# A change to a kernel

A Trainium2 kernel in raw Bass. Each change is traced through the code before it is run; then its result is given, and at the end why.

## The inputs

From the reference program:

~~~python
kernel_name = 'mk_gnn_resnorm_d1_gnn_r8_41c574'
_drawn_inputs = setup_inputs
def setup_inputs(seed: int=0):
    np.random.seed(seed)
    _w = jnp.asarray
    def _rec_inputs():
        import jax
        import jax.numpy as jnp
        _gk = jax.random.key(seed)
        x = -0.0003713 + 1 * jax.random.normal(jax.random.fold_in(_gk, 1), (6250, 128), jnp.float32)
        _s = jax.random.randint(jax.random.fold_in(_gk, 2), (50000,), 0, 6250, jnp.int32)
        _d = jax.random.randint(jax.random.fold_in(_gk, 3), (50000,), 0, 6250, jnp.int32)
        _loop = jnp.arange(6250, dtype=jnp.int32)
        src = jnp.concatenate([_s, _d, _loop])
        dst = jnp.concatenate([_d, _s, _loop])
        _o = jnp.argsort(dst, stable=True)
        src = src[_o]
        dst = dst[_o]
        edge_attr_128 = 9.41057e-06 + 1 * jax.random.normal(jax.random.fold_in(_gk, 12), (106250, 128), jnp.float32)
        return (x, src, dst, edge_attr_128)
    x, src, dst, edge_attr_128 = _rec_inputs()
    def _L0_gnn_setup():
        import jax, jax.numpy as jnp
        import numpy as np
        N_NODES = 12500
        N_EDGES = 200000
        D_NODE = 128
        D_EDGE = 128
        D_GLOB = 16
        D_HID = 256
        N_GRAPHS = 64
        key = jax.random.key(seed)
        ks = jax.random.split(key, 8)
        x = jax.random.normal(ks[0], (N_NODES, D_NODE), dtype=jnp.float32)
        edge_index = jax.random.randint(ks[1], (2, N_EDGES), 0, N_NODES, dtype=jnp.int64)
        edge_attr = jax.random.normal(ks[2], (N_EDGES, D_EDGE), dtype=jnp.float32)
        u = jax.random.normal(ks[3], (N_GRAPHS, D_GLOB), dtype=jnp.float32)
        batch = jnp.sort(jax.random.randint(ks[4], (N_NODES,), 0, N_GRAPHS, dtype=jnp.int64))
        d_in = D_NODE + D_EDGE + D_GLOB
        W1 = jax.random.normal(ks[5], (d_in, D_HID), dtype=jnp.float32) / np.sqrt(d_in)
        b1 = jnp.zeros((D_HID,), dtype=jnp.float32)
        W2 = jax.random.normal(ks[6], (D_HID, D_NODE), dtype=jnp.float32) / np.sqrt(D_HID)
        b2 = jnp.zeros((D_NODE,), dtype=jnp.float32)
        return {'x': x, 'edge_index': edge_index, 'edge_attr': edge_attr, 'u': u, 'batch': batch, 'W1': W1, 'b1': b1, 'W2': W2, 'b2': b2}
    _L0_gnn_all = _L0_gnn_setup()
    _L0_gnn_in = {k: v for k, v in _L0_gnn_all.items() if k in ('u', 'W1', 'b1', 'W2', 'b2')}
    del _L0_gnn_all
    return {'x': x, 'src': src, 'dst': dst, 'edge_attr_128': edge_attr_128, 'L0_gnn_u': _L0_gnn_in['u'], 'L0_gnn_W1': _L0_gnn_in['W1'], 'L0_gnn_b1': _L0_gnn_in['b1'], 'L0_gnn_W2': _L0_gnn_in['W2'], 'L0_gnn_b2': _L0_gnn_in['b2']}
def setup_inputs(seed=0):
    import zlib
    import numpy as np
    out = dict(_drawn_inputs(seed))
    spreads = {'L0_gnn_b1': (0.0, 0.31), 'L0_gnn_b2': (0.0, 0.1)}
    factors = {}
    for name, (base, spread) in spreads.items():
        noise = np.random.default_rng([zlib.crc32(name.encode()), seed]).standard_normal(out[name].shape)
        drawn = base * np.exp(spread * noise) if base else spread * noise
        out[name] = jnp.asarray(drawn.astype(out[name].dtype))
    for name, factor in factors.items():
        out[name] = (out[name] * factor).astype(out[name].dtype)
    return out
~~~

## The kernel

This version passes the check below. Parts that the changes do not touch are left out, as marked.

~~~python
from contextlib import ExitStack
import concourse.bass as bass
from concourse import mybir
ALU = mybir.AluOpType
ACT = mybir.ActivationFunctionType
AX_X = mybir.AxisListType.X
F32 = mybir.dt.float32
# ... lines 8 to 19 stand in the diff
BUFFERS = 5
AHEAD = 5
IT = 6
BASE_PITCH = 8
BLOCK = 512
# ... lines 25 to 35 stand in the diff
    n_edges = edges.shape[0]
    d_glob = u.shape[1]
    hid = w1.shape[1]
    m_chunks = hid // P
    assert d == P and hid % P == 0 and w1.shape[0] == 2 * d + d_glob
# ... lines 41 to 51 stand in the diff
    late0 = n_big * BLOCK
    half = BLOCK // 2
    odd0 = late0 + 3 * half
# ... lines 55 to 60 left out
    n_pieces = len(pieces)
    A, B, C_, ODD, E, END = range(n_big, n_pieces)
    LAST = n_big - 1
    x_slot = [sum(p[2] for p in pieces[:n]) for n in range(n_pieces)]
    x_slots = sum(p[2] for p in pieces)
# ... lines 66 to 72 stand in the diff
    hidden_step = [batch_first.index(c) for c in complete_at]
    out_step = [min(h + 1, n_batch) for h in hidden_step]
    y_step = out_step
    moments_step = [o + (n < LAST) for n, o in enumerate(out_step)]
# ... lines 77 to 83 stand in the diff
                   + list(zip(LATE_TURN_STEP, late_parts)))
    x_order = [n for _, part in turns for n in part]
    turned_at = {part[0]: k for k, (_, part) in enumerate(turns)}
    x_load_at = {1: 0} | {complete_at[n - 1]: n for n in range(1, n_big)}
    hidden_x_step = [max(h - 1, turns[turned_at[n]][0] + 1) for n, h in enumerate(hidden_step[:n_big])]
    last_x_step = hidden_x_step[LAST]
    gen_steps = n_edges // (GEN_TILES * P)
    gen_rest = n_edges - gen_steps * GEN_TILES * P
# ... lines 92 to 96 left out
    with ExitStack() as ctx:
        def sb(name, shape, dt=F32):
            return ctx.enter_context(nc.sbuf_tensor(name, shape, dt))
        def psum(name, shape):
            return ctx.enter_context(nc.psum_tensor(name, shape, F32))
        def sem(name):
            return ctx.enter_context(nc.semaphore(name))
        edge_ring = sb("edge_ring", [P, SLOTS, TILES, d])
        onehot = sb("onehot", [P, BUFFERS, PAIR * TILES, WIN])
        sums = sb("sums", [P, 2, PAIR, d])
        agg_t = sb("agg_t", [P, agg_cols])
        dst_rows = sb("dst_rows", [P, C, EDGES_WIN], I32)
        local_rows = sb("local_rows", [P, C, EDGES_WIN])
        local_t = sb("local_t", [P, n_grp * TILES])
        base_rows = -(-n_grp // IT)
        base_row = sb("base_row", [1, base_rows * IT], I32)
        bases = sb("bases", [1, base_rows * BASE_PITCH], I32)
# ... lines 114 to 121 stand in the diff
        late_base = sb("late_base", [P, len(least_at)])
        row_no = sb("row_no", [P, 1])
        viol = sb("viol", [P, 6, C])
        extreme = sb("extreme", [P, 2, C])
# ... lines 126 to 128 left out
        iota = sb("iota", [P, BLOCK])
        ident = sb("ident", [P, P])
        w1_x = sb("w1_x", [P, hid])
# ... lines 132 to 134 left out
        b1_col = sb("b1_col", [P, m_chunks])
        bias = sb("bias", [P, m_chunks])
        w2_sb = sb("w2_sb", [P, m_chunks, d])
        b2_rows = sb("b2_rows", [P, d])
        half_b2 = sb("half_b2", [P, d])
# ... lines 140 to 146 stand in the diff
        stats = sb("stats", [P, x_slots, 6])
        mean_var = sb("mean_var", [P, x_slots, 2])
        eps_col = sb("eps_col", [P, 1])
        std = sb("std", [P, x_slots])
        rstd = sb("rstd", [P, x_slots])
# ... lines 152 to 160 stand in the diff
        def rows(n, buffer):
            _, p, j = pieces[n]
            return buffer[0:p, x_slot[n]:x_slot[n] + j]
        def hidden_bank(n, m):
# ... lines 165 to 172 stand in the diff
            return slice(node0 - late0, node0 - late0 + p * j)
        def part_cols(k):
            return slice(late_cols(late_parts[k][0]).start, late_cols(late_parts[k][-1]).stop)
        def hidden_out(n, m):
            _, p, j = pieces[n]
# ... lines 178 to 184 stand in the diff
        weights_landed = sem("weights_landed")
        edges_landed = [sem(f"edges_landed{i}") for i in range(SLOTS)]
        x_landed = [sem(f"x_landed{k}") for k in range(len(turns))]
        consts_ready = sem("consts_ready")
# ... lines 189 to 200 left out
        group_summed = sem("group_summed")
        batch_copied = sem("batch_copied")
# ... lines 203 to 206 left out
        rel_t_ready = sem("rel_t_ready")
# ... lines 208 to 211 left out
        x_t_ready = sem("x_t_ready")
        late_x_summed = sem("late_x_summed")
        late_x_kept = sem("late_x_kept")
        late_added = sem("late_added")
        hidden_summed = sem("hidden_summed")
# ... lines 217 to 232 left out
        gen_added = sem("gen_added")
# ... lines 234 to 246 left out
        gen_normalized = sem("gen_normalized")
# ... lines 248 to 253 stand in the diff
        assert per_bank * len(turned_to) >= TILES
        WORST_STEP = out_step[1] - 2
        CHECK0 = WORST_STEP - 4
        assert out_step[0] < WORST_STEP and CHECK0 >= 0
        n_stores = 2 + (n_pieces - n_big) + 1
        block = ctx.enter_context(nc.Block())
        @block.sync
        def _(sp):
            dst_full = dst[0:full_grp * EDGES_GRP].rearrange("(g c e) -> g c e", c=C, e=EDGES_WIN)
            sp.dma_start(dst_rows[0:pad0], dst_full[0:pad0]).then_inc(dst_landed, 16)
            def load_group(g):
                slot = g % SLOTS
# ... lines 266 to 288 stand in the diff
                node0, p, j = pieces[n]
# ... lines 290 to 313 left out
            def store(n0, n1):
                node0, p, j = pieces[n0]
                nodes = sum(pieces[n][1] * pieces[n][2] for n in range(n0, n1))
                src = x_all[0:p, x_slot[n0]:x_slot[n0] + (n1 - n0) * j].rearrange("p (n j) f -> p n (j f)", j=j)
                to = out[node0:node0 + nodes, :].rearrange("(n p j) f -> p n (j f)", p=p, j=j)
# ... lines 319 to 367 left out
        def _(pool):
# ... lines 369 to 372 left out
            nc.gpsimd.iota(iota[:], [[1, BLOCK]], base=0, channel_multiplier=0,
                           allow_small_or_imprecise_dtypes=True).then_inc(consts_ready, 1)
            nc.gpsimd.memset(ident[:], 0.0).then_inc(consts_ready, 1)
            pool.wait_ge(consts_ready, 2)
            nc.gpsimd.affine_select(out=ident[:], in_=ident[:], compare_op=ALU.not_equal, fill=1.0, base=0,
                                    pattern=[[-1, P]], channel_multiplier=1).then_inc(consts_ready, 1)
            nc.gpsimd.memset(to_window[:], 1.0).then_inc(pool_step, 1)
            pool.wait_ge(pool_step, 1)
            nc.gpsimd.affine_select(out=to_window[:], in_=to_window[:], compare_op=ALU.is_ge, fill=0.0, base=0,
                                    pattern=[[1, P]], channel_multiplier=-WIN).then_inc(pool_step, 1)
# ... lines 383 to 388 stand in the diff
                pool.wait_ge(x_turned, k + 1)
                for n in turns[k][1]:
                    _, p, j = pieces[n]
                    xn = rows(n, x_all)
                    nc.gpsimd.tensor_tensor(xn, xn, half_b2[0:p].unsqueeze(1).broadcast_to([p, j, d]),
                                            ALU.add).then_inc(xb_ready, 1)
            def scale_rows(n):
                _, p, j = pieces[n]
                pool.wait_ge(rstd_ready, n + 1)
                for slot in range(x_slot[n], x_slot[n] + j):
                    last = nc.gpsimd.tensor_scalar(x_all[0:p, slot], x_all[0:p, slot], mean_var[0:p, slot, 0:1],
                                                   rstd[0:p, slot:slot + 1], ALU.subtract, ALU.mult)
                last.then_inc(late_normalized, 1)
# ... lines 402 to 409 left out
        def _(act):
# ... lines 411 to 424 left out
            for to, src in loads:
                act.dma_start(to, src, allow_slow_non_contiguous=True).then_inc(weights_landed, 16)
            lt = local_t[:].rearrange("p (g t) -> p t g", t=TILES)
            t0 = 0
# ... lines 429 to 446 stand in the diff
                if 2 <= part[0] < n_big:
                    act.wait_ge(hidden_summed, m_chunks * (part[0] - 1))
                at = 0
                for n in part:
                    _, p, j = pieces[n]
                    to = x_t[:, n % 2] if n < n_big else x_t_late[:, late_cols(n)]
                    last = nc.scalar.copy(to.rearrange("f (p j) -> f j p", j=j),
# ... lines 454 to 474 stand in the diff
            def root(n):
                _, p, _ = pieces[n]
                act.wait_ge(moments_ready, n + 1)
                nc.scalar.activation(rows(n, std), rows(n, mean_var)[:, :, 1], ACT.Sqrt,
                                     bias=eps_col[0:p]).then_inc(std_ready, 1)
            for b in range(n_batch):
# ... lines 481 to 484 left out
                if b == 1:
                    act.wait_ge(bias_summed, 1)
                    for m in range(m_chunks):
                        last = nc.scalar.activation(bias[:, m:m + 1], out_ps[:, m:m + 1], ACT.Identity,
                                                    bias=b1_col[:, m:m + 1])
                    last.then_inc(bias_ready, 1)
                    act.wait_ge(bias_ready, 1)
                for n in range(LAST):
                    if root_step[n] == b:
                        root(n)
# ... lines 495 to 512 stand in the diff
                act.wait_ge(gen_start, 1)
                def gen_piece(n, p):
                    act.wait_ge(gen_x_turned, n + 1)
                    nc.scalar.copy(x_t[:, 0, 0:p], xt_ps[:, 0:p]).then_inc(gen_x_t_ready, 1)
                    for m in range(m_chunks):
                        act.wait_ge(gen_hidden_summed, m_chunks * n + m + 1)
# ... lines 519 to 527 left out
        def _(dve):
# ... lines 529 to 534 left out
            for n, (g, least) in enumerate(least_at):
                last = nc.vector.tensor_scalar(late_base[:, n:n + 1], row_no[:], g - 0.5, float(least),
                                               ALU.is_gt, ALU.mult)
            last.then_inc(pad_set, 1)
# ... lines 539 to 545 left out
            nc.vector.tensor_copy(base_f[0:n_grp], dst_rows[0:n_grp, :, 0]).then_inc(prep, 1)
            dve.wait_ge(prep, PREP_BASE_F)
            nc.vector.tensor_scalar(rel[0:n_grp], base_f[0:n_grp], base_f[0:n_grp, 0:1], None,
                                    ALU.subtract).then_inc(rel_ready, 1)
            nc.vector.tensor_tensor(local_rows[0:n_grp], dst_rows[0:n_grp],
# ... lines 551 to 569 stand in the diff
                if b >= BUFFERS:
                    dve.wait_ge(batch_turned, b - BUFFERS + 1)
                if k == 1:
                    nc.vector.tensor_scalar(place[:, b % BUFFERS, 0], iota[:, 0:SPAN], rel_cols[:, g:g + 1], None,
                                            ALU.is_equal).then_inc(place_ready, 1)
                else:
                    cols = iota[:, 0:SPAN].unsqueeze(1).broadcast_to([P, k, SPAN])
                    at = rel_cols[:, g:g + k].unsqueeze(2).broadcast_to([P, k, SPAN])
                    nc.vector.tensor_tensor(place[:, b % BUFFERS, 0:k], cols, at, ALU.is_equal).then_inc(place_ready, 1)
# ... lines 579 to 586 left out
            def add_batch(b):
                for i, g in enumerate(groups(b)):
# ... lines 589 to 594 left out
                    to = agg_t[:, bass.ds(loaded["bases"][g % IT], SPAN)]
                    nc.vector.tensor_tensor(to, to, turn_ps[:, i * SPAN:(i + 1) * SPAN],
                                            ALU.add).then_inc(group_added, 1)
            def norm_step(n, step):
                _, p, j = pieces[n]
                y_n, stats_n, moments_n = rows(n, x_all), rows(n, stats), rows(n, mean_var)
                std_n, rstd_n = rows(n, std), rows(n, rstd)
                if step == 0:
                    dve.wait_ge(out_summed, n + 1)
                    dve.wait_ge(xb_ready, x_order.index(n) + 1)
                    y_flat = y_n.rearrange("p j f -> p (j f)")
                    nc.vector.scalar_tensor_tensor(
                        out=y_flat, in0=y_flat, scalar=2.0, in1=out_bank(n)[0:p, 0:j * d],
                        op0=ALU.mult, op1=ALU.add).then_inc(y_ready, 1)
                elif step == 1:
                    dve.wait_ge(y_ready, n + 1)
                    for jj in range(j):
                        last = nc.vector.bn_stats(stats_n[:, jj], y_n[:, jj])
                    last.then_inc(stats_ready, 1)
                elif step == 2:
                    dve.wait_ge(stats_ready, n + 1)
                    for jj in range(j):
                        last = nc.vector.bn_aggr(moments_n[:, jj], stats_n[:, jj])
                    last.then_inc(moments_ready, 1)
                elif step == 3:
                    dve.wait_ge(std_ready, n + 1)
                    nc.vector.reciprocal(rstd_n, std_n).then_inc(rstd_ready, 1)
                elif step == 4:
                    dve.wait_ge(rstd_ready, n + 1)
                    for jj in range(j):
                        last = nc.vector.tensor_scalar(y_n[:, jj], y_n[:, jj], moments_n[:, jj, 0:1],
                                                       rstd_n[:, jj:jj + 1], ALU.subtract, ALU.mult)
                    last.then_inc(normalized, 1)
# ... lines 628 to 634 stand in the diff
            def check(step):
                if step == 0:
                    nc.vector.tensor_reduce(extreme[0:n_grp, 0], local_rows[0:n_grp], AX_X, ALU.max)
                elif step == 1:
                    nc.vector.tensor_reduce(extreme[0:n_grp, 1], local_rows[0:n_grp], AX_X, ALU.min).then_inc(prep, 1)
                elif step == 2:
# ... lines 641 to 649 left out
                    nc.vector.tensor_scalar(viol[0:n_grp, 5], rel[0:n_grp], -1.0, None, ALU.mult).then_inc(prep, 1)
# ... lines 651 to 664 left out
            dve.wait_ge(agg_zeroed, 1)
# ... lines 666 to 672 stand in the diff
                for m in range(made_by[b - 1] if b > 0 else 2, made_by[b]):
                    make_onehot(m)
                    make_place(m - 1)
                if b == n_batch - AHEAD - 1:
                    make_place(n_batch - 1)
                if CHECK0 <= b < CHECK0 + 3:
                    check(b - CHECK0)
                for n in range(END):
                    if y_step[n] == b:
                        norm_step(n, 0)
                    if moments_step[n] == b:
                        norm_step(n, 1)
                        norm_step(n, 2)
                    if scale_step[n] == b:
# ... lines 687 to 696 stand in the diff
                nc.vector.memset(agg_t[:], 0.0).then_inc(gen_zeroed, 1)
                dve.wait_ge(gen_zeroed, 1)
                def gen_match(tiles, tile_rows, t0, rel_count, tiles_before, adds_before):
# ... lines 700 to 705 left out
                    nc.vector.tensor_scalar(gen_rel[0:tile_rows, t0:t0 + tiles], gen_rel[0:tile_rows, t0:t0 + tiles],
                                            -float(BLOCK), None, ALU.add).then_inc(gen_rel_ready, 1)
                    dve.wait_ge(gen_rel_ready, rel_count)
# ... lines 709 to 715 stand in the diff
                dve.wait_ge(gen_rel_ready, 1)
                for nb in range(gen_blocks):
                    nc.vector.tensor_scalar(gen_onehot[0:gen_rest, 0], iota[0:gen_rest],
                                            gen_rel[0:gen_rest, GEN_TILES:], None,
                                            ALU.is_equal).then_inc(gen_onehot_ready, 1)
                    dve.wait_ge(gen_tile_used, nb + 1)
                    nc.vector.tensor_scalar(gen_rel[0:gen_rest, GEN_TILES:], gen_rel[0:gen_rest, GEN_TILES:],
                                            -float(BLOCK), None, ALU.add).then_inc(gen_rel_ready, 1)
# ... lines 724 to 726 left out
                with dve.Fori(0, gen_steps) as s:
                    dve.wait_ge(gen_landed, 32 * s + 64)
                    nc.vector.tensor_copy(gen_rel[:, 0:GEN_TILES], gen_dst[:, 0:GEN_TILES]).then_inc(gen_rel_ready, 1)
# ... lines 730 to 734 left out
                def gen_piece(n, p, loads):
# ... lines 736 to 741 left out
                    nc.vector.scalar_tensor_tensor(out=y_n, in0=y_n, scalar=2.0, in1=out_ps[0:p, 0:d],
                                                   op0=ALU.mult, op1=ALU.add).then_inc(gen_y_ready, 1)
# ... lines 744 to 751 left out
                    nc.vector.tensor_scalar(y_n, y_n, mean_var[0:p, 0, 0:1], rstd[0:p, 0:1],
                                            ALU.subtract, ALU.mult).then_inc(gen_normalized, 1)
                with dve.Fori(0, gen_x) as n:
                    gen_piece(n, P, 1)
# ... lines 756 to 798 stand in the diff
            def turn_x(k):
# ... lines 800 to 802 left out
                else:
                    of = late_parts.index(part)
                    pe.wait_ge(x_landed[n_big + of], 48 if ODD in part else 32)
                if k > 0:
                    pe.wait_ge(x_t_ready, k)
                at = 0
                for n in part:
                    _, p, j = pieces[n]
                    for jj in range(j):
# ... lines 812 to 822 stand in the diff
            def sum_hidden_x(n):
                pe.wait_ge(x_t_ready, turned_at[n] + 1)
                if n > 0:
                    pe.wait_ge(hidden_ready, m_chunks * n)
                for m in range(m_chunks):
                    nc.tensor.matmul(hidden_bank(n, m), w1_x[:, m * P:(m + 1) * P], x_t[:, n % 2],
                                     start=True, stop=False)
            def sum_hidden_a(n):
                node0, p, j = pieces[n]
# ... lines 832 to 848 stand in the diff
                    pe.wait_ge(flag_ready, 1)
                pe.wait_ge(hidden_ready, m_chunks * (n + 1))
                for jj in range(j):
                    for m in range(m_chunks):
                        last = nc.tensor.matmul(out_bank(n)[0:p, jj * d:(jj + 1) * d],
                                                hidden_out(n, m)[:, jj * p:(jj + 1) * p],
                                                w2_sb[:, m], start=(m == 0), stop=(m == m_chunks - 1))
                last.then_inc(out_summed, 1)
            pe.wait_ge(local_t_ready, 1)
            for b in range(n_batch):
# ... lines 859 to 871 left out
                if b == 1:
                    pe.wait_ge(weights_landed, 16 * n_weights)
                    for m in range(m_chunks):
                        last = nc.tensor.matmul(out_ps[:, m:m + 1], w1_u[:, m * P:(m + 1) * P], u_col[:],
                                                start=True, stop=True)
                    last.then_inc(bias_summed, 1)
                if b == WORST_STEP:
                    pe.wait_ge(worst_ready, 1)
                    pe.wait_ge(y_ready, 1)
                    nc.tensor.transpose(out_ps[0:1, worst_at], worst[0:n_grp, 0:1],
                                        ident[0:n_grp, 0:n_grp]).then_inc(worst_turned, 1)
# ... lines 883 to 898 stand in the diff
                if b == last_x_step:
                    pe.wait_ge(x_t_ready, len(turns))
# ... lines 901 to 907 stand in the diff
            with pe.If(general > 0):
                pe.wait_ge(gen_start, 1)
                flat = edge_ring[:].rearrange("p s r f -> p (s r) f")
# ... lines 911 to 913 left out
                for nb in range(nbs):
# ... lines 915 to 921 stand in the diff
                        n = nbs * s + nb
                        pe.wait_ge(gen_landed, 32 * s + 64)
# ... lines 924 to 930 stand in the diff
                    pe.wait_ge(gen_x_landed, 16 * n + 16 * loads)
                    nc.tensor.transpose(xt_ps[:, 0:p], x_all[0:p, 0], ident[0:p, 0:p]).then_inc(gen_x_turned, 1)
                    pe.wait_ge(gen_x_t_ready, n + 1)
                    for m in range(m_chunks):
                        nc.tensor.matmul(hid_ps[m][:, 0:p], w1_x[:, m * P:(m + 1) * P], x_t[:, 0, 0:p],
# ... lines 936 to 938 left out
                    pe.wait_ge(gen_hidden_ready, m_chunks * n + m_chunks)
                    for m in range(m_chunks):
                        last = nc.tensor.matmul(out_ps[0:p, 0:d], hid_t[:, 0, m, 0:p], w2_sb[:, m],
                                                start=(m == 0), stop=(m == m_chunks - 1))
                    last.then_inc(gen_out_summed, 1)
# ... lines 944 to 963 left out
~~~

## The check

Each version is built for the chip and then run in the instruction-level simulator with its race detector on. The run must end, and the outputs must be finite and agree with the reference within bounds. A version can fail by a data race, a semaphore race, a deadlock, NaN or inf, wrong values, a read of memory that it has not written, or a refusal by the build. The simulator fills memory that was never written with NaN and refuses most reads of bytes that still belong to an earlier tile.

## Change 1, to the kernel above

~~~diff
--- before.py
+++ after.py
@@ -8,12 +8,13 @@
 I32 = mybir.dt.int32
 P = 128
 WIN = 32
-R = 3
+R = 6
 C = 4
-ROWS = 128
-TILES = C * R
+HALF = P // 2
+SUPER = 2
+TILES = SUPER * R
 SPAN = 112
-EDGES_WIN = R * ROWS
+EDGES_WIN = R * HALF
 EDGES_GRP = C * EDGES_WIN
 SLOTS = 12
 PAIR = 2
@@ -25,11 +26,10 @@
 J = BLOCK // P
 EPS = 1e-5
 GEN_TILES = 10
-COMPLETE_AT = [6, 12, 18, 24, 30, 36, 40, 46, 52, 58, 60, 64, 66, 67, 68]
-SINGLE0 = 66
+COMPLETE_AT = [6, 12, 18, 24, 30, 36, 40, 46, 52, 58, 60, 64, 66, 68, 68]
 LATE_LOAD_AT = [2, 3, 4, 5, 7, 8]
 LATE_TURN_STEP = [3, 5, 6]
-LATE_SUM_STEP = [5, 6, 7]
+LATE_SUM_STEP = [5, 6, 6, 7, 8]
 def gnn_resnorm_kernel(nc: bass.Bass, x: bass.AP, dst: bass.AP, edges: bass.AP, u: bass.AP,
                        w1: bass.AP, b1: bass.AP, w2: bass.AP, b2: bass.AP, out: bass.AP):
     n_nodes, d = x.shape
@@ -41,11 +41,10 @@
     full_grp = n_edges // EDGES_GRP
     rest_edges = n_edges - full_grp * EDGES_GRP
     n_grp = full_grp + 1
-    rest_wins, part_edges = divmod(rest_edges, EDGES_WIN)
-    rest_rows, rest_tiles = divmod(part_edges, R)
-    last_wins = rest_wins + 1
+    rest_rows, rest_tiles = divmod(rest_edges, R)
+    swapped = slice(1, full_grp, 2)
     agg_cols = (n_nodes // BLOCK + 1) * BLOCK
-    assert rest_wins < C and 0 < rest_tiles and 0 < rest_rows < ROWS
+    assert 0 < rest_tiles and 0 < rest_rows < HALF
     pad0 = (n_grp - 1) // WIN * WIN
     assert n_grp <= P and agg_cols >= n_nodes - 1 + SPAN
     n_big = 10
@@ -66,7 +65,7 @@
     complete_at = COMPLETE_AT + [n_grp]
     assert len(complete_at) == n_pieces
     least_at = [(complete_at[n], pieces[n + 1][0]) for n in range(n_pieces - 1)]
-    batch_first = list(range(0, SINGLE0, PAIR)) + list(range(SINGLE0, n_grp)) + [n_grp]
+    batch_first = list(range(0, n_grp, PAIR)) + [n_grp]
     n_batch = len(batch_first) - 1
     def groups(b):
         return range(batch_first[b], batch_first[b + 1])
@@ -77,7 +76,7 @@
     root_step = [m + 1 for m in moments_step]
     scale_step = root_step
     pool_scaled = range(LAST, E)
-    assert all(a < b for a, b in zip(hidden_step, hidden_step[1:])) and hidden_step[END] == n_batch
+    assert all(a <= b for a, b in zip(hidden_step, hidden_step[1:])) and hidden_step[END] == n_batch
     made_by = [min(b + 3 + sum(hidden_step[n] <= b for n in range(AHEAD - 2)), n_batch) for b in range(n_batch)]
     late_parts = [(A, B), (C_, ODD), (E, END)]
     turns = sorted([(1 if n == 0 else out_step[n - 1], (n,)) for n in range(n_big)]
@@ -114,8 +113,10 @@
         rel = sb("rel", [P, C])
         rel_t = sb("rel_t", [C, P])
         win_row = sb("win_row", [C, 1])
+        row_win = sb("row_win", [P, 1])
         rel_cols = sb("rel_cols", [P, n_grp])
         to_window = sb("to_window", [C, P])
+        to_swapped = sb("to_swapped", [C, P])
         place = sb("place", [P, BUFFERS, PAIR, SPAN])
         base_f = sb("base_f", [P, C])
         least_base = sb("least_base", [P, 1])
@@ -140,7 +141,7 @@
         x_all = sb("x_all", [P, x_slots, d])
         x_t = sb("x_t", [P, 2, BLOCK])
         x_t_late = sb("x_t_late", [P, n_nodes - late0])
-        x_hid_late = sb("x_hid_late", [P, m_chunks, 2 * half])
+        x_hid_late = sb("x_hid_late", [P, m_chunks, 3 * half])
         hid_t = sb("hid_t", [P, 2, m_chunks, BLOCK])
         hid_t_late = local_rows[:].rearrange("p c e -> p (c e)")[:, 0:3 * m_chunks * half].rearrange(
             "p (n m h) -> p n m h", n=3, m=m_chunks)
@@ -152,9 +153,9 @@
         gen_dst = sb("gen_dst", [P, GEN_TILES + 1], I32)
         gen_rel = sb("gen_rel", [P, GEN_TILES + 1])
         gen_onehot = edge_ring[:, 2, 0:2 * J].rearrange("p (h t) f -> p h (t f)", h=2)
-        sum_ps = psum("sum_ps", [P, BLOCK])
+        sum_ps = psum("sum_ps", [P, PAIR, BLOCK])
         turn_ps = psum("turn_ps", [P, BLOCK])
-        keep_ps = [psum(f"keep_ps{m}", [P, BLOCK]) for m in range(m_chunks)]
+        keep_ps = psum("keep_ps", [P, BLOCK])
         xt_ps = psum("xt_ps", [P, BLOCK])
         hid_ps = [psum(f"hid_ps{m}", [P, BLOCK]) for m in range(m_chunks)]
         out_ps = psum("out_ps", [P, BLOCK])
@@ -165,8 +166,8 @@
             _, p, j = pieces[n]
             if n < n_big:
                 return hid_ps[m][:]
-            bank, at = {A: (hid_ps[0], 0), B: (hid_ps[1], 0), C_: (keep_ps[0], 0), ODD: (xt_ps, 0),
-                        E: (keep_ps[1], 0), END: ((xt_ps, 2 * P), (keep_ps[1], P))[m]}[n]
+            bank, at = {A: (hid_ps[0], 0), B: (hid_ps[1], 0), C_: (hid_ps[0], 0), ODD: (xt_ps, 0),
+                        E: (keep_ps, 0), END: ((xt_ps, 2 * P), (keep_ps, P))[m]}[n]
             return bank[:, at + m * p * j:at + (m + 1) * p * j]
         def late_cols(n):
             node0, p, j = pieces[n]
@@ -178,7 +179,7 @@
             to = hid_t[:, n % 2, m] if n < n_big else hid_t_late[:, (n - n_big) % 3, m, 0:p * j]
             return to
         def out_bank(n):
-            return {B: hid_ps[0], ODD: hid_ps[0], E: hid_ps[1]}.get(n, out_ps)
+            return {B: hid_ps[1], ODD: hid_ps[1], E: hid_ps[0]}.get(n, out_ps)
         pad_set = sem("pad_set")
         dst_landed = sem("dst_landed")
         bases_landed = sem("bases_landed")
@@ -248,6 +249,7 @@
         gen_stored = sem("gen_stored")
         PREP_BASE_F, PREP_LOCAL, PREP_EXTREME, PREP_VIOL, PREP_WORST_ROW = 2, 3, 4, 5, 6
         rel_at, spread_at, worst_at = (slice(n * P, n * P + n_grp) for n in range(3))
+        win_at = slice(3 * P, 3 * P + 1)
         n_weights = 7
         per_bank = BLOCK // n_grp
         turned_to = [xt_ps, hid_ps[0]]
@@ -266,23 +268,17 @@
                 if g >= SLOTS:
                     sp.wait_ge(group_summed, g - SLOTS + 1)
                 if g < full_grp:
-                    sp.dma_start(edge_ring[0:ROWS, slot].rearrange("p (c r) f -> p c (r f)", c=C),
+                    sp.dma_start(edge_ring[:, slot].rearrange("p (s r) f -> p s (r f)", s=SUPER),
                                  edges[g * EDGES_GRP:(g + 1) * EDGES_GRP, :]
-                                 .rearrange("(c p r) f -> p c (r f)", c=C, p=ROWS)).then_inc(edges_landed[slot], 16)
+                                 .rearrange("(s p r) f -> p s (r f)", s=SUPER, p=P)).then_inc(edges_landed[slot], 16)
                     return
                 at = g * EDGES_GRP
-                for c in range(rest_wins):
-                    sp.dma_start(edge_ring[0:ROWS, slot, c * R:(c + 1) * R].rearrange("p r f -> p (r f)"),
-                                 edges[at:at + EDGES_WIN, :].rearrange("(p r) f -> p (r f)", r=R)
-                                 ).then_inc(edges_landed[slot], 16)
-                    at += EDGES_WIN
                 src = edges[at:at + rest_rows * R, :].rearrange("(p r) f -> p (r f)", r=R)
-                t = rest_wins * R
-                to = edge_ring[0:rest_rows, slot, t:t + R].rearrange("p r f -> p (r f)")
+                to = edge_ring[0:rest_rows, slot, 0:R].rearrange("p r f -> p (r f)")
                 cut = rest_rows // 16 * 16
                 sp.dma_start(to[0:cut], src[0:cut]).then_inc(edges_landed[slot], 16)
                 sp.dma_start(to[cut:rest_rows], src[cut:rest_rows]).then_inc(edges_landed[slot], 16)
-                sp.dma_start(edge_ring[rest_rows:rest_rows + 1, slot, t:t + rest_tiles],
+                sp.dma_start(edge_ring[rest_rows:rest_rows + 1, slot, 0:rest_tiles],
                              edges[n_edges - rest_tiles:n_edges, :].rearrange("(o r) f -> o r f", o=1)
                              ).then_inc(edges_landed[slot], 16)
             def load_x(n):
@@ -383,6 +379,11 @@
             pool.wait_ge(pool_step, 2)
             nc.gpsimd.affine_select(out=to_window[:], in_=to_window[:], compare_op=ALU.is_ge, fill=0.0,
                                     base=WIN - 1, pattern=[[-1, P]], channel_multiplier=WIN).then_inc(consts_ready, 1)
+            pool.wait_ge(consts_ready, 4)
+            by_window = to_window[:].rearrange("c (a b e) -> c a b e", a=2, b=2)
+            by_swapped = to_swapped[:].rearrange("c (a b e) -> c a b e", a=2, b=2)
+            nc.gpsimd.tensor_copy(by_swapped[:, :, 0], by_window[:, :, 1])
+            nc.gpsimd.tensor_copy(by_swapped[:, :, 1], by_window[:, :, 0]).then_inc(consts_ready, 1)
             nc.gpsimd.memset(agg_t[:], 0.0).then_inc(agg_zeroed, 1)
             pool.wait_ge(half_b2_ready, 1)
             def add_half_b2(k):
@@ -429,18 +430,19 @@
             for n, ps in enumerate(turned_to):
                 act.wait_ge(local_turned, n + 1)
                 t1 = min(t0 + per_bank, TILES)
-                last = nc.scalar.copy(lt[0:ROWS, t0:t1],
-                                      ps[0:ROWS, 0:(t1 - t0) * n_grp].rearrange("p (t g) -> p t g", g=n_grp))
+                last = nc.scalar.copy(lt[:, t0:t1],
+                                      ps[:, 0:(t1 - t0) * n_grp].rearrange("p (t g) -> p t g", g=n_grp))
                 t0 = t1
             last.then_inc(local_t_ready, 1)
             def copy_batch(b):
-                k = len(groups(b))
                 act.wait_ge(group_summed, batch_first[b + 1])
                 if b >= 2:
                     act.wait_ge(batch_turned, b - 1)
-                w = C * WIN if b < n_batch - 1 else last_wins * WIN
-                nc.scalar.copy(sums[0:w, b % 2, 0:k], sum_ps[0:w, 0:k * d].rearrange("s (k f) -> s k f", k=k)
-                               ).then_inc(batch_copied, 1)
+                if b < n_batch - 1:
+                    nc.scalar.copy(sums[:, b % 2], sum_ps[:, :, 0:d]).then_inc(batch_copied, 1)
+                    return
+                nc.scalar.copy(sums[:, b % 2, 0], sum_ps[:, 0, 0:d])
+                nc.scalar.copy(sums[0:WIN, b % 2, 1], sum_ps[0:WIN, 1, 0:d]).then_inc(batch_copied, 1)
             def copy_x_t(k):
                 part = turns[k][1]
                 act.wait_ge(x_turned, k + 1)
@@ -454,21 +456,22 @@
                                           xt_ps[:, at:at + p * j].rearrange("f (j p) -> f j p", j=j))
                     at += p * j
                 last.then_inc(x_t_ready, 1)
-            def keep_chunk(m):
-                act.wait_ge(late_x_summed, m + 1)
-                nc.scalar.copy(x_hid_late[:, m], keep_ps[m][:, 0:2 * half]).then_inc(late_x_kept, 1)
+            def keep_chunk(k, m):
+                act.wait_ge(late_x_summed, m_chunks * k + m + 1)
+                cols = part_cols(0) if k == 0 else late_cols(C_)
+                nc.scalar.copy(x_hid_late[:, m, cols], keep_ps[:, 0:cols.stop - cols.start]).then_inc(late_x_kept, 1)
             def relu(n):
                 _, p, j = pieces[n]
                 for m in range(m_chunks):
                     if n < n_big or n == END:
                         act.wait_ge(hidden_summed, m_chunks * n + m + 1)
-                    elif n <= B:
+                    elif n <= C_:
                         act.wait_ge(late_added, m_chunks * (n - A) + m + 1)
                     else:
                         act.wait_ge(hidden_summed, m_chunks * (n + 1))
                     if m == 0 and (2 <= n < n_big or n >= n_big + 3):
                         act.wait_ge(out_summed, n - 1 if n < n_big else n - 2)
-                    src = x_hid_late[:, m, late_cols(n)] if A <= n <= B else hidden_bank(n, m)
+                    src = x_hid_late[:, m, late_cols(n)] if A <= n <= C_ else hidden_bank(n, m)
                     nc.scalar.activation(hidden_out(n, m).rearrange("h (j p) -> h j p", j=j),
                                          src.rearrange("h (p j) -> h j p", j=j), ACT.Relu,
                                          bias=bias[:, m:m + 1]).then_inc(hidden_ready, 1)
@@ -495,18 +498,18 @@
                 for n in range(n_pieces):
                     if hidden_step[n] == b:
                         relu(n)
-                for n in range(LAST, E):
+                for n in range(LAST, C_):
                     if root_step[n] == b:
                         root(n)
-                if LATE_SUM_STEP[0] == b:
-                    for m in range(m_chunks):
-                        keep_chunk(m)
+                for i in range(2 * m_chunks):
+                    if LATE_SUM_STEP[i] == b:
+                        keep_chunk(*divmod(i, m_chunks))
                 for k, (turn_step, _) in enumerate(turns):
                     if turn_step == b:
                         copy_x_t(k)
             relu(END)
-            root(E)
-            root(END)
+            for n in range(C_, n_pieces):
+                root(n)
             act.wait_ge(flag_ready, 1)
             general = act.value_load(flag[0:1, 0:1], min_val=0, max_val=1)
             with act.If(general > 0):
@@ -551,19 +554,20 @@
                                     base_f[0:n_grp].unsqueeze(2).broadcast_to([n_grp, C, EDGES_WIN]),
                                     ALU.subtract).then_inc(prep, 1)
             dve.wait_ge(rel_turned, 1)
-            nc.vector.tensor_scalar(rel_t[:, 0:n_grp], out_ps[0:C, rel_at], win_row[:], None,
-                                    ALU.subtract).then_inc(rel_t_ready, 1)
+            nc.vector.tensor_copy(rel_t[:, 0:n_grp], out_ps[0:C, rel_at]).then_inc(rel_t_ready, 1)
             dve.wait_ge(rel_spread, 1)
-            nc.vector.tensor_scalar(rel_cols[:], out_ps[:, spread_at], row_no[:], None,
+            nc.vector.tensor_tensor(row_win[:], row_no[:], out_ps[:, win_at], ALU.subtract).then_inc(rel_t_ready, 1)
+            dve.wait_ge(rel_t_ready, 2)
+            nc.vector.tensor_scalar(rel_cols[:], out_ps[:, spread_at], row_win[:], None,
                                     ALU.add).then_inc(rel_cols_ready, 1)
             dve.wait_ge(prep, PREP_LOCAL)
             def make_onehot(b):
                 g, k = batch_first[b], len(groups(b))
                 if b >= BUFFERS:
                     dve.wait_ge(group_summed, batch_first[b - BUFFERS + 1])
-                loc = local_t[0:ROWS, g * TILES:(g + k) * TILES].unsqueeze(2).broadcast_to([ROWS, k * TILES, WIN])
-                cols = iota[0:ROWS, 0:WIN].unsqueeze(1).broadcast_to([ROWS, k * TILES, WIN])
-                nc.vector.tensor_tensor(onehot[0:ROWS, b % BUFFERS, 0:k * TILES], cols, loc,
+                loc = local_t[:, g * TILES:(g + k) * TILES].unsqueeze(2).broadcast_to([P, k * TILES, WIN])
+                cols = iota[:, 0:WIN].unsqueeze(1).broadcast_to([P, k * TILES, WIN])
+                nc.vector.tensor_tensor(onehot[:, b % BUFFERS, 0:k * TILES], cols, loc,
                                         ALU.is_equal).then_inc(onehot_ready, 1)
             def make_place(b):
                 g, k = batch_first[b], len(groups(b))
@@ -628,7 +632,7 @@
             def add_x_hidden(n):
                 dve.wait_ge(hidden_summed, m_chunks * (n + 1))
                 if n == A:
-                    dve.wait_ge(late_x_kept, m_chunks)
+                    dve.wait_ge(late_x_kept, 2 * m_chunks)
                 for m in range(m_chunks):
                     xh = x_hid_late[:, m, late_cols(n)]
                     nc.vector.tensor_tensor(xh, hidden_bank(n, m), xh, ALU.add).then_inc(late_added, 1)
@@ -666,7 +670,7 @@
             for b in range(n_batch):
                 if b == WORST_STEP + 1:
                     check(3)
-                for n in (A, B):
+                for n in (A, B, C_):
                     if hidden_step[n] == b:
                         add_x_hidden(n)
                 add_batch(b)
@@ -687,10 +691,17 @@
                         norm_step(n, 3)
                         if n not in pool_scaled:
                             norm_step(n, 4)
-            norm_step(E, 3)
-            norm_step(E, 4)
-            for step in range(5):
+            for step in range(3):
+                norm_step(ODD, step)
+            norm_step(C_, 3)
+            for step in range(3):
+                norm_step(E, step)
+            norm_step(ODD, 3)
+            for step in range(3):
                 norm_step(END, step)
+            for n in (E, END):
+                norm_step(n, 3)
+                norm_step(n, 4)
             general = dve.value_load(flag[0:1, 0:1], min_val=0, max_val=1)
             with dve.If(general > 0):
                 dve.wait_ge(gen_start, 1)
@@ -709,7 +720,7 @@
                     dve.wait_ge(gen_added, adds_before)
                 def gen_add(nb):
                     at = agg_t[:, bass.ds(nb * BLOCK, BLOCK)]
-                    nc.vector.tensor_tensor(at, at, sum_ps[:, :], ALU.add).then_inc(gen_added, 1)
+                    nc.vector.tensor_tensor(at, at, sum_ps[:, 0, :], ALU.add).then_inc(gen_added, 1)
                 dve.wait_ge(gen_landed, 32)
                 nc.vector.tensor_copy(gen_rel[0:gen_rest, GEN_TILES:], gen_dst[0:gen_rest, GEN_TILES:]
                                       ).then_inc(gen_rel_ready, 1)
@@ -756,43 +767,54 @@
                 gen_piece(gen_x, gen_odd, 2)
         @block.tensor
         def _(pe):
-            pe.wait_ge(consts_ready, 4)
+            pe.wait_ge(consts_ready, 5)
             pe.wait_ge(rel_ready, 1)
             nc.tensor.transpose(out_ps[0:C, rel_at], rel[0:n_grp, :], ident[0:n_grp, 0:n_grp]).then_inc(rel_turned, 1)
             pe.wait_ge(rel_t_ready, 1)
-            nc.tensor.matmul(out_ps[:, spread_at], to_window[:], rel_t[:, 0:n_grp], start=True,
+            nc.tensor.matmul(out_ps[:, win_at], to_window[:], win_row[:], start=True, stop=True)
+            nc.tensor.matmul(out_ps[:, spread_at], to_window[:], rel_t[:, 0:n_grp], start=True, stop=True)
+            swapped_at = slice(spread_at.start + swapped.start, spread_at.start + swapped.stop, swapped.step)
+            nc.tensor.matmul(out_ps[:, swapped_at], to_swapped[:], rel_t[:, swapped], start=True,
                              stop=True).then_inc(rel_spread, 1)
             pe.wait_ge(prep, PREP_LOCAL)
             for t in range(TILES):
-                c, r = divmod(t, R)
+                s, r = divmod(t, R)
                 ps, col = turned_to[t // per_bank], t % per_bank
-                last = nc.tensor.transpose(ps[0:ROWS, col * n_grp:(col + 1) * n_grp], local_rows[0:n_grp, c, r::R],
-                                           ident[0:n_grp, 0:n_grp])
+                last = nc.tensor.transpose(ps[:, col * n_grp:(col + 1) * n_grp],
+                                           local_rows[0:n_grp].rearrange("g c e -> g (c e)")
+                                           [:, s * P * R + r:(s + 1) * P * R:R], ident[0:n_grp, 0:n_grp])
                 if col == per_bank - 1 or t == TILES - 1:
                     last.then_inc(local_turned, 1)
-            def sum_group(b, i, g):
-                slot, bank = g % SLOTS, sum_ps[:, i * d:(i + 1) * d]
-                pe.wait_ge(edges_landed[slot], 16 * (g // SLOTS + (1 if g < full_grp else rest_wins + 3)))
-                for r in range(R):
-                    for c in range(C if g < full_grp else last_wins):
-                        whole = g < full_grp or c < rest_wins
-                        p = ROWS if whole else rest_rows + (r < rest_tiles)
-                        last = nc.tensor.matmul(bank[c * WIN:(c + 1) * WIN],
-                                                onehot[0:p, b % BUFFERS, i * TILES + c * R + r],
-                                                edge_ring[0:p, slot, c * R + r],
-                                                start=(r == 0), stop=(r == R - 1))
-                last.then_inc(group_summed, 1)
+            def sum_window(b, i, g, s, h, r, p):
+                slot, rows_h = g % SLOTS, slice(h * HALF, h * HALF + p)
+                place_at = 2 * s + (h if i == 0 or g == full_grp else 1 - h)
+                return nc.tensor.matmul(sum_ps[place_at * WIN:(place_at + 1) * WIN, i, 0:d],
+                                        onehot[rows_h, b % BUFFERS, i * TILES + s * R + r],
+                                        edge_ring[rows_h, slot, s * R + r],
+                                        start=(r == 0), stop=(r == R - 1))
             def sum_batch(b):
                 pe.wait_ge(onehot_ready, b + 1)
-                for i, g in enumerate(groups(b)):
-                    sum_group(b, i, g)
+                for g in groups(b):
+                    pe.wait_ge(edges_landed[g % SLOTS], 16 * (g // SLOTS + (1 if g < full_grp else 3)))
+                whole = [g for g in groups(b) if g < full_grp]
+                for r in range(R):
+                    for s in range(SUPER):
+                        for h in range(2):
+                            for i, g in enumerate(whole):
+                                last = sum_window(b, i, g, s, h, r, HALF)
+                                if (r, s, h) == (R - 1, SUPER - 1, 1):
+                                    last.then_inc(group_summed, 1)
+                if b == n_batch - 1:
+                    for r in range(R):
+                        last = sum_window(b, 1, full_grp, 0, 0, r, rest_rows + (r < rest_tiles))
+                    last.then_inc(group_summed, 1)
             def turn_batch(b):
                 pe.wait_ge(batch_copied, b + 1)
                 pe.wait_ge(place_ready, b + 1)
                 if b > 0:
                     pe.wait_ge(group_added, batch_first[b])
-                w = C * WIN if b < n_batch - 1 else last_wins * WIN
-                for i in range(len(groups(b))):
+                for i, g in enumerate(groups(b)):
+                    w = C * WIN if g < full_grp else WIN
                     last = nc.tensor.matmul(turn_ps[:, i * SPAN:(i + 1) * SPAN], sums[0:w, b % 2, i],
                                             place[0:w, b % BUFFERS, i], start=True, stop=True)
                 last.then_inc(batch_turned, 1)
@@ -812,11 +834,13 @@
                         last = nc.tensor.transpose(xt_ps[:, at:at + p], x_all[0:p, x_slot[n] + jj], ident[0:p, 0:p])
                         at += p
                 last.then_inc(x_turned, 1)
-            def sum_x_kept():
-                pe.wait_ge(x_t_ready, turned_at[A] + 1)
-                for m in range(m_chunks):
-                    nc.tensor.matmul(keep_ps[m][:, 0:2 * half], w1_x[:, m * P:(m + 1) * P], x_t_late[:, part_cols(0)],
-                                     start=True, stop=True).then_inc(late_x_summed, 1)
+            def sum_x_kept(k, m):
+                pe.wait_ge(x_t_ready, turned_at[late_parts[k][0]] + 1)
+                if k + m > 0:
+                    pe.wait_ge(late_x_kept, m_chunks * k + m)
+                cols = part_cols(0) if k == 0 else late_cols(C_)
+                nc.tensor.matmul(keep_ps[:, 0:cols.stop - cols.start], w1_x[:, m * P:(m + 1) * P], x_t_late[:, cols],
+                                 start=True, stop=True).then_inc(late_x_summed, 1)
             def sum_x_late(n, m, clear):
                 nc.tensor.matmul(hidden_bank(n, m), w1_x[:, m * P:(m + 1) * P], x_t_late[:, late_cols(n)],
                                  start=clear, stop=False, skip_group_check=True)
@@ -832,17 +856,19 @@
                 pe.wait_ge(group_added, complete_at[n])
                 if A <= n <= B:
                     pe.wait_ge(hidden_ready, m_chunks * n_big)
+                elif n == C_:
+                    pe.wait_ge(late_added, m_chunks)
                 for m in range(m_chunks):
                     if n == END:
                         pe.wait_ge(hidden_ready, m_chunks * (ODD + m + 1))
                     nc.tensor.matmul(hidden_bank(n, m), w1_a[:, m * P:(m + 1) * P], agg_t[:, node0:node0 + p * j],
-                                     start=A <= n <= B, stop=True, skip_group_check=n > B).then_inc(hidden_summed, 1)
+                                     start=A <= n <= C_, stop=True, skip_group_check=n > C_).then_inc(hidden_summed, 1)
             def sum_out(n):
                 _, p, j = pieces[n]
                 if 0 < n <= A:
                     pe.wait_ge(y_ready, n)
                 elif n in (B, E):
-                    pe.wait_ge(late_added, m_chunks * (1 if n == B else 2))
+                    pe.wait_ge(late_added, m_chunks * (2 if n == B else 3))
                 elif n > A:
                     pe.wait_ge(y_ready, {C_: A, ODD: B, END: C_}[n] + 1)
                 if n == 1:
@@ -883,16 +909,12 @@
                 for k, (turn_step, _) in enumerate(turns):
                     if turn_step == b:
                         turn_x(k)
-                if LATE_SUM_STEP[0] == b:
-                    sum_x_kept()
-                if LATE_SUM_STEP[1] == b:
-                    pe.wait_ge(x_t_ready, turned_at[C_] + 1)
-                    pe.wait_ge(late_x_kept, 1)
-                    for m in range(m_chunks):
-                        sum_x_late(C_, m, m == 0)
-                if LATE_SUM_STEP[2] == b:
+                for i in range(2 * m_chunks):
+                    if LATE_SUM_STEP[i] == b:
+                        sum_x_kept(*divmod(i, m_chunks))
+                if LATE_SUM_STEP[2 * m_chunks] == b:
                     pe.wait_ge(x_t_ready, turned_at[E] + 1)
-                    pe.wait_ge(late_x_kept, 2)
+                    pe.wait_ge(late_x_kept, 2 * m_chunks)
                     sum_x_late(E, 0, True)
                     sum_x_late(E, 1, False)
                     sum_x_late(END, 1, False)
@@ -901,7 +923,9 @@
                     sum_x_late(ODD, 0, True)
                     sum_x_late(ODD, 1, False)
                     sum_x_late(END, 0, False)
+            sum_out(ODD)
             sum_hidden_a(END)
+            sum_out(E)
             sum_out(END)
             pe.wait_ge(flag_ready, 1)
             general = pe.value_load(flag[0:1, 0:1], min_val=0, max_val=1)
@@ -915,7 +939,7 @@
                     pe.wait_ge(gen_onehot_ready, nb + 1)
                     if nb > 0:
                         pe.wait_ge(gen_added, nb)
-                    nc.tensor.matmul(sum_ps[:, :], flat[0:gen_rest, GEN_TILES], gen_onehot[0:gen_rest, 0],
+                    nc.tensor.matmul(sum_ps[:, 0, :], flat[0:gen_rest, GEN_TILES], gen_onehot[0:gen_rest, 0],
                                      start=True, stop=True).then_inc(gen_tile_used, 1)
                 with pe.Fori(0, gen_steps) as s:
                     with pe.Fori(0, nbs) as nb:
@@ -924,7 +948,7 @@
                         pe.wait_ge(gen_added, nbs + n)
                         for t in range(GEN_TILES):
                             pe.wait_ge(gen_onehot_ready, nbs + GEN_TILES * n + (t + 1))
-                            nc.tensor.matmul(sum_ps[:, :], flat[:, t], gen_onehot[:, t % 2],
+                            nc.tensor.matmul(sum_ps[:, 0, :], flat[:, t], gen_onehot[:, t % 2],
                                              start=(t == 0), stop=(t == GEN_TILES - 1)).then_inc(gen_tile_used, 1)
                 pe.wait_ge(gen_added, nbs * (1 + gen_steps))
                 def gen_piece(n, p, loads):
~~~

### Trace

1. Hunks in order.
- Constants: R=6, HALF=64, SUPER=2, TILES=12; COMPLETE_AT, LATE_SUM_STEP; SINGLE0 removed.
- Rest split, `swapped`, `batch_first`, assert relaxed to `<=`.
- SBUF: `row_win`, `to_swapped`, `x_hid_late` 2 to 3 halves.
- PSUM: `sum_ps` two banks, `keep_ps` one; bank maps for C_, E, END, B, ODD.
- `win_at` in `out_ps`; edge loads as (s p r).
- Pool builds `to_swapped`, `consts_ready` 5.
- ACT: local copies, `copy_batch`, `keep_chunk`, `relu`, root order.
- DVE: `rel_t`, `row_win`, one-hot rows, `add_x_hidden` for C_, tail order, `gen_add`.
- PE: spread matmuls, transposes, `sum_window`, `turn_batch`, kept sums, waits, tail, gen banks.

2. Sizes. EDGES_WIN is 6·64=384 and EDGES_GRP 1536, as before (3·128). full_grp=69, rest 266, n_grp=70, rest_rows 44, rest_tiles 2. Ring and one-hot do not grow. SBUF grows by 2048+512+4 bytes per partition; the visible tensors sum to about 196 KB against 208 KiB. PSUM: 2+1+1+1+2+1 = 8 banks, exactly all.

3. Edge layout. The load puts edge 1536g+768s+6p+r at partition p, tile 6s+r. The transpose takes columns `s * P * R + r:(s + 1) * P * R:R`: 128 values 768s+6p+r, the same map. Partition half h is therefore window 2s+h. per_bank=7; twelve tiles go 7 and 5, and `local_turned` rises at t=6 and t=11. Group 69 waits 16·(5+3)=128: slot 9 had five loads (80) plus three DMAs (48). K is 45 for r<2 and 44 after, matching 264+2 edges. Agreed.

4. Swap. For i=1, g<69, window 2s+h lands in quadrant 2s+1-h. `to_swapped` exchanges 32-column blocks in each pair, and `swapped` is 1..67 step 2: 34 columns on both sides, output columns 129 to 195. Group 68 is even; 69 is unswapped in both places. Formerly rel_cols was rel-win_row+row_no; now it is rel+(row_no-win of the physical quadrant), so the offset within the block is right in either case.

5. Is `to_swapped` or `win_row` read early? Pool waits `consts_ready` 4, then copies; both copies touch partitions 0-3, one Q7 core, and the second increments to 5, which PE awaits. `win_row`'s writer is left out, but DVE read it in the old `rel_t` instruction, so its ordering stood before that point; PE reads it after `rel_t_ready` 1, raised there. `row_win` takes one PSUM input, legal. The second `rel_t_ready` increment needs `rel_spread`, after PE's wait for 1, so neither wait can be met by the wrong increment. DVE waits 2 before using `row_win`. Bank `out_ps`: rel copy precedes the matmuls, and reads follow `rel_spread`.

6. Window matmuls. Do two row tiles meet in one bank × quadrant? Bank 0: h=0 writes quadrants 0,2 and h=1 writes 1,3. Bank 1: h=0 writes 1,3 and h=1 writes 0,2. Within a batch no bank × quadrant sees both halves. Batch 33 wrote bank 1 quadrant 0 from h=1; batch 34's group 69 writes it from h=0. The printed `turn_batch(33)` waits `batch_copied` 34, though the exact place of `sum_batch(34)` in the loop is left out. The Trainium skill's PSUM page quotes AWS against different row tiles in one bank at once, while the collision it measured was in one bank × quadrant. That leaves a doubt for (h0,i0) then (h1,i0), both bank 0, different quadrants. It does not reach the measured error case.

7. Accumulation bits. `start=(r == 0)` clears one bank × quadrant, and each window owns one; the Trainium skill's PSUM page calls groups in different quadrants independent. `group_summed`: group i's increment sits on its own last matmul (r=5,s=1,h=1), so slot reuse is safe. Batch 34 gives 69 then 70, and `copy_batch(34)` waits 70. It copies all rows of bank 0 and rows 0-31 of bank 1; `turn_batch` uses w=128 and 32. The first copy has no increment, but ScalarE is strict FIFO and the second increments.

8. Schedule. n_batch=35. hidden_step = 3,6,9,12,15,18,20,23,26,29,30,32,33,34,34,35. out_step for A..END = 31,33,34,35,35,35. So C_ gets y and moments in the loop at 34; its scale (35) and ODD, E, END fall after the loop. ACT roots LAST, A, B at 31, 32, 34, then C_..END after. DVE's tail covers C_ step 3, ODD 0-3, E 0-4, END 0-4; steps 4 of C_ and ODD belong to `pool_scaled` (9..13). Every piece once, counters in order. made_by[29]=35, and `make_place(34)` comes at b=29. WORST_STEP=5, CHECK0=1.

9. Completeness. Group 68 starts at edge 104448, about node 6144. With ODD 106 nodes and E, END 128 each (inferred from 362 nodes left; `pieces` is left out), END starts near 6122, a margin of many deviations (about 2.5 nodes). Group 66 starts near 5963, over 5888. The fallback flag should stay 0.

10. Kept sums. Late turns are k=1 (step 3), k=3 (5), k=4 (6). PE: b=5 (0,0); b=6 (0,1) after kept 1, then (1,0) after kept 2 and x_t_ready 4; b=7 (1,1) after kept 3; b=8 E after kept 4. ACT keeps at 5, 6, 6, 7, and copy k=3 is at b=5. At b=6 PE's `turn_x(4)` precedes the sums and needs x_t_ready 4. No cycle. Columns 0:512 and 512:768 fill `x_hid_late` exactly. `late_added` awaits kept 4.

11. Hidden banks. C_ overwrites hid_ps[0] after late_added 2 (A read). B's output goes to hid_ps[1] after late_added 4; ODD's after y_ready 12; E's to hid_ps[0] after late_added 6; END's to `out_ps` after y_ready 13. END chunk 0 in `xt_ps` waits hidden_ready 28 (ODD read) and chunk 1 in `keep_ps` waits 30 (E read). E uses 0:256 and END 256:384. relu ODD, E, END wait out_summed 11, 12, 13 for the three hid_t_late slots.

12. Is there a tail deadlock? PE `sum_out(ODD)` needs relu(ODD) at ACT b=34 and y_ready 12. `sum_hidden_a(END)` needs group_added 70, from DVE before its tail. ACT relu(END) needs that and out_summed 13. DVE `norm_step(C_, 3)` needs root(C_), after relu(END). PE END waits y_ready 13, set by DVE at b=34. Nothing loops back.

13. Weighing: indices, banks and counters close. The riskiest access is the two 64-row tiles writing one bank of `sum_ps`; `place_at = 2 * s + (h if i == 0 or g == full_grp else 1 - h)` keeps them in distinct quadrants. Some doubt remains over the stricter bank wording and unseen loop lines. The forecast is a pass.

Verdict before the run: it passes the check (chance of passing: 77 in 100).

### Result

The version passed the check. It also gave the right result on a Trainium2 chip.

## Why change 1 passed

A near version deadlocked:

~~~text
DeadlockException: Deadlock detected!
simulate(): machine quiescent with 12 timeline(s) still parked — deadlock:
  Core 0: DVE waits for ACT, ACT waits for DVE.
  The program has branches, so an instruction said to be still to come may never run.
  Core 0: DVE is stuck at I-1707 (Reciprocal, kernel.py:625): std_ready (Sem164) is 12 and must be >= 15. ACT I-630 (Activation, kernel.py:481) would add 1, but ACT is stuck at it; 1 more instruction would add to it.
  Core 0: ACT is stuck at I-630 (Activation, kernel.py:481): moments_ready (Sem163) is 13 and must be >= 15. DVE I-1716 (BNStatsAggregate, kernel.py:621) would add 1, but comes 5 instructions after I-1707, where DVE is stuck.
[cut]
~~~

From that version to this one:

~~~diff
--- before.py
+++ after.py
@@ -499,5 +499,5 @@
                     if hidden_step[n] == b:
                         relu(n)
-                for n in range(LAST, E):
+                for n in range(LAST, C_):
                     if root_step[n] == b:
                         root(n)
@@ -509,6 +509,6 @@
                         copy_x_t(k)
             relu(END)
-            root(E)
-            root(END)
+            for n in range(C_, n_pieces):
+                root(n)
             act.wait_ge(flag_ready, 1)
             general = act.value_load(flag[0:1, 0:1], min_val=0, max_val=1)
@@ -692,8 +692,15 @@
                         if n not in pool_scaled:
                             norm_step(n, 4)
-            norm_step(E, 3)
-            norm_step(E, 4)
-            for step in range(5):
+            for step in range(3):
+                norm_step(ODD, step)
+            norm_step(C_, 3)
+            for step in range(3):
+                norm_step(E, step)
+            norm_step(ODD, 3)
+            for step in range(3):
                 norm_step(END, step)
+            for n in (E, END):
+                norm_step(n, 3)
+                norm_step(n, 4)
             general = dve.value_load(flag[0:1, 0:1], min_val=0, max_val=1)
             with dve.If(general > 0):
@@ -917,5 +924,7 @@
                     sum_x_late(ODD, 1, False)
                     sum_x_late(END, 0, False)
+            sum_out(ODD)
             sum_hidden_a(END)
+            sum_out(E)
             sum_out(END)
             pe.wait_ge(flag_ready, 1)
~~~

The easiest break is the tail. `out_step` is 35 for ODD and E while the last b of the loops on ACT, DVE and PE is 34, so these loops never reach any step of ODD and E from output on, nor C_'s root and scaling. `root_step[C_]` is 35.

The near version's tail named only E and END. ACT ran `root(E)`, which needs `moments_ready` 15 (E is piece 14). The count was 13, pieces 0 to C_, since nothing aggregated ODD or E. DVE sat first at `norm_step(E, 3)`, needing `std_ready` 15 with 12, because C_ and ODD had no root. One aggregate (END's) and two roots were still to come, so neither count could pass 14. PE likewise lacked `sum_out(ODD)` and `sum_out(E)`.

This version adds `norm_step(ODD, step)` and E's steps 0 to 2 on DVE, `for n in range(C_, n_pieces):` on ACT, and both `sum_out` calls on PE. Moments then reach 14, 15, 16 in the order ACT waits for them, each before the DVE wait on that piece's std.

The rule, from the code and the message: a cumulative wait for n+1 needs every earlier piece to have added.

The trace in hindsight. Steps 8 and 12 decided it: step 8 found which pieces fall after the loop and counted each once; step 12 followed the three queues' tail waits, though it left the `moments_ready` and `std_ready` pair mostly to step 8's "counters in order". Step 2's 196 KB and step 9's piece sizes rest on left-out lines, and step 6's reuse of `sum_ps` on an unseen place in the loop. The build settles that the space fits. The chip run gave the right result, which answers step 6's doubt about two row tiles in one bank for that run; it does not overturn the stricter wording from AWS in the PSUM page of the Trainium skill.

To carry over. When a schedule change moves pieces to or past the loop's last step, list for each piece which of its steps the loop still runs, and check that the tail on every engine runs the rest in the order of the cumulative semaphore counts.
